# A change to a kernel

A Trainium2 kernel in raw Bass. Each change is traced through the code before it is run; then its result is given, and at the end why.

## The inputs

From the reference program:

~~~python
kernel_name = 'mk_macaron_d2_jaxref_r8_c2bab6'
~~~

The reference program's inputs, by name, type and shape:

~~~text
L0_attn_x: float32 [4, 1024, 128]
L0_attn_qkv_w: float32 [384, 128]
L0_attn_qkv_b: float32 [384]
L0_attn_proj_w: float32 [128, 128]
L0_attn_proj_b: float32 [128]
L0_ffn_W_r: float32 [128, 128]
L0_ffn_W_k: float32 [128, 128]
L0_ffn_W_v: float32 [128, 128]
L0_ffn_mu_r: float32 [128]
L0_ffn_mu_k: float32 [128]
L1_attn_Wq: float32 [128, 128]
L1_attn_bq: float32 [128]
L1_attn_Wk: float32 [128, 128]
L1_attn_bk: float32 [128]
L1_attn_Wv: float32 [128, 128]
L1_attn_bv: float32 [128]
L1_attn_Wo: float32 [128, 128]
L1_attn_bo: float32 [128]
L1_ffn_norm_scale: float32 [128]
L1_ffn_w_router: float32 [8, 128]
L1_ffn_w_up: float32 [8, 512, 128]
L1_ffn_w_down: float32 [8, 128, 256]
~~~

## The kernel

This version passes the check below. Parts that the changes do not touch are left out, as marked.

~~~python
from contextlib import ExitStack
import numpy as np
import concourse.bass as bass
from concourse import mybir
F32 = mybir.dt.float32
BF16 = mybir.dt.bfloat16
I32 = mybir.dt.int32
U32 = mybir.dt.uint32
ALU = mybir.AluOpType
ACT_FN = mybir.ActivationFunctionType
AX_X = mybir.AxisListType.X
P = 128
BATCH, SEQ, DIM = 4, 1024, 128
TOKENS = BATCH * SEQ
TILES = TOKENS // P
TPB = SEQ // P
BANK = 512
TPG = BANK // P
GROUPS = TILES // TPG
HEADS, HD = 16, 8
VW = HD + 1
EXPERTS, TOPK, HIDDEN = 8, 2, 256
LN_EPS, RMS_EPS = 1e-5, 1e-6
GUESS = float(0x5F3759DF)
HALVES = 2
HALF = TILES // HALVES
HALF_GROUPS = GROUPS // HALVES
# ... lines 28 to 30 left out
SLOT_TILES = HALF * TOPK + EXPERTS - 1
SLOTS = SLOT_TILES * P
UNIT = 2
UNITS = (SLOT_TILES + UNIT - 1) // UNIT
NG, NB, AHEAD, RING = 4, 2, 3, 8
# ... lines 36 to 46 left out
PAIRS = HEADS // 2
HPG = 4
HEAD_GROUPS = HEADS // HPG
# ... lines 50 to 62 left out
L_LAG, L_START, NQ, NS, NST = HEAD_GROUPS, 1, 3, 8, 3
# ... lines 64 to 71 left out
        self.count, self.use, self.after, self.count_at = [0] * 8, {}, {}, {}
    def fill(self, key, bank):
        self.use[key] = (bank, self.count[bank])
# ... lines 75 to 77 left out
        self.after[stage] = list(self.count)
def attention_queries(b):
    yield OTHER, ("norm", b, 0)
    for half in range(HALVES):
# ... lines 82 to 93 left out
    for half in range(HALVES):
# ... lines 95 to 150 left out
def side_mixes(first, last):
    out = []
    for j in range(first, last, 2):
        out += after_each_other(side_mix(j), side_mix(j + 1), 2)
    return out
def after_each_other(first, second, lag):
    first, second = list(first), list(second)
    out = first[:lag]
    first = first[lag:]
    while first or second:
        out += first[:1] + second[:1]
        first, second = first[1:], second[1:]
    return out
def route_part(r, part, tiles):
    g = range(part * HALF_GROUPS // 2, (part + 1) * HALF_GROUPS // 2)
# ... lines 166 to 171 left out
def route_slots(r):
    for c in range(TOPK):
# ... lines 174 to 179 left out
def transfers(kind, r):
    return [(kind, r, at, c) for at in range(HALF) for c in range(TOPK)]
def plan_start(k):
# ... lines 183 to 185 left out
    side = [(kind, g) for kinds in (("mn",), ("mt",), ("mk", "mr"), ("mv",), ("ms",)) for g in (2, 3) for kind in kinds]
    later = [("x_stats", g) for g in range(4, GROUPS)]
    for _, piece in attention_queries(0):
        k.start.append(piece)
        if piece[0] == "norms" and later:
            k.start.append(later.pop(0))
        elif piece[0] == "split":
            k.start.append(side.pop(0))
# ... lines 194 to 197 left out
    for piece in k.start:
        if piece[0] in MIX_BANKS:
            k.banks.fill((piece[0], 0, piece[1]), MIX_BANKS.index(piece[0]) + 4 * (piece[1] == 1))
        elif key := bank_key(piece):
            k.banks.fill(key, 4 + ring % 4)
            ring += 1
    k.banks.end("start")
def plan_attention(k):
    k.true_after = {}
    works, k.a_plan, k.a_sums = [], [], []
    begin = {0: [list(attention_queries(1)) + list(attention_maxima(1))]}
    for b in range(2, BATCH):
        mixed = ("factors", b * TPB, (b + 1) * TPB)
        begin.setdefault(FIRST_AT[b], []).append(side_mixes(2 * b - FIRST_MIXES, 2 * b - FIRST_MIXES + 2) + [(OTHER, mixed)])
    done, next_batch = set(), 2
    for b in range(1, BATCH):
        begin.setdefault(STEPS_PER_BATCH * (b - 1) + A_LAG + 1, []).append(list(attention_values(b)))
    scatters = []
    for n in range(len(A_STEPS) + A_LAG):
# ... lines 217 to 222 left out
        if b < BATCH and {("max", b - 1), ("val", b - 1, 1, 1), ("factors", b * TPB, (b + 1) * TPB)} <= done:
            begin.setdefault(n + 1, []).append(list(attention_queries(b)) + list(attention_maxima(b)))
            next_batch += 1
        for piece in out:
            if piece[0] == "stats" and piece[2] == HALVES - 1:
                b = piece[1]
                mix = [(OTHER, ("factors", b * TPB, (b + 1) * TPB))]
                mix += side_mixes(FIRST_MIXES + 2 * b, FIRST_MIXES + 2 * b + 2)
                begin.setdefault(n + 1, []).append(mix)
        if ("ms", FIRST_MIXES + HALF_GROUPS - 1) in out:
            routes = list(route_part(0, 0, HALF)) + list(route_part(0, 1, 0)) + list(route_slots(0))
# ... lines 234 to 240 stand in the diff
        if n >= A_LAG and A_STEPS[n - A_LAG][3] == TPB - 1:
            sums = A_STEPS[n - A_LAG][:3]
            works.insert(0, list(attention_divide(*sums)))
        k.a_plan.append(out)
        k.a_sums.append(sums)
    k.a_left = works
    assert [work[0][1] for work in works] == [("div", BATCH - 1, HEAD_GROUPS - 1, HALVES - 1)] and not scatters, (works, scatters)
    order = [piece for out in k.a_plan for piece in out]
    for b in range(1, BATCH):
        assert any(("max", b) in out for out in k.a_plan[:STEPS_PER_BATCH * b])
# ... lines 251 to 253 left out
    for piece in [p for out in k.a_plan for p in out]:
        if key := bank_key(piece):
            k.banks.fill(key, AUX)
# ... lines 257 to 264 left out
    if piece[0] in MIX_BANKS:
        return (piece[0], 1, piece[1])
    if piece[0] in ("xt", "norms", "bound", "max", "div", "turn", "proj"):
        return piece
    if piece[0] in ("lxt", "lz", "lv", "lkt", "lstate", "ldiv", "lturn", "lproj", "rext", "rscore", "rcount"):
        return piece
    return None
def plan_linear(k):
    works, k.l_plan, k.l_sums = [], [], []
    first, second = k.l_more, list(linear_prepare(1))
# ... lines 275 to 289 stand in the diff
    def fill(pieces):
        nonlocal ring
        for piece in pieces:
            if key := bank_key(piece):
                k.banks.fill(key, (6, 7)[ring % 2])
                ring += 1
    fill(k.l_first)
    for n in range(len(L_STEPS) + L_LAG):
        before, state, sums = [], None, None
        if n < len(L_STEPS):
            g, c, gr = L_STEPS[n]
            if (c, gr) == (L_START, 0):
# ... lines 302 to 305 left out
                if g + 2 < GROUPS:
                    ahead = list(linear_prepare(g + 2))
                    works.append(ahead)
                    before.append(("lnorm", g + 2))
# ... lines 310 to 320 left out
        if n >= L_LAG and L_STEPS[n - L_LAG][2] == HEAD_GROUPS - 1:
            sums = (n - L_LAG) // HEAD_GROUPS
            works.insert(0, list(linear_finish(sums)))
        extra = later.get(n, []) + scatters[:1]
        scatters = scatters[1:]
        if routes:
            extra.append(routes.pop(0)[1])
        if ("lstats", HALF_GROUPS - 1) in out:
            routes += list(route_part(2, 0, HALF)) + list(route_part(2, 1, 0)) + list(route_slots(2))
        if ("lstats", HALF_GROUPS + 1) in out:
            routes += list(route_part(3, 0, TPB))
        if ("rplace", 2) in extra:
            scatters = transfers("scat", 2)
        fill(extra)
        k.l_plan.append((before, state, out, extra))
        k.l_sums.append(sums)
    k.l_left = [piece for work in works for _, piece in work] + [piece for _, piece in routes] + scatters
# ... lines 338 to 340 left out
def plan_loop(k, r):
    slots = [[] for _ in range(2 * (UNITS + 3))]
    for g in range(HALF_GROUPS):
        slots[5 + 2 * g].append(("keep", r, g))
    works = []
    if r == 0:
        works = k.a_left + [[(OTHER, ("factors", TILES - TPB, TILES - TPG))] + list(side_mix(SIDE_MIXES - 2))]
# ... lines 348 to 375 stand in the diff
        assert order.index(("mx", SIDE_MIXES - 1)) > max(order.index((kind, SIDE_MIXES - 2)) for kind in ("mk", "mr"))
    assert not works and (r != 2 or ("rweight", 3) in [piece for one in slots for piece in one])
    plan = [(slots[2 * u], slots[2 * u + 1]) for u in range(UNITS + 3)]
    k.e_plan[r] = plan
    for u in range(UNITS + 3):
        first, second = plan[u]
        if u < UNITS:
            k.banks.fill(("egt", r, u), 0)
        for piece in first:
            if key := bank_key(piece):
                k.banks.fill(key, SIDE_BANK)
        if 0 <= u - 1 < UNITS:
            for i in range(unit_width(u - 1)):
                k.banks.fill(("eup", r, u - 1, i), 2 + 2 * ((u - 1) % 2) + i)
        for piece in second:
            if key := bank_key(piece):
                k.banks.fill(key, SIDE_BANK)
        if 0 <= u - 2 < UNITS:
            k.banks.fill(("eht", r, u - 2), 6)
        if 0 <= u - 3 < UNITS:
            k.banks.fill(("edown", r, u - 3), 7)
def all_banks_free(E, k, stage):
    for bank in range(8):
# ... lines 399 to 432 left out
def dve_norm_factors(V, k, tiles=slice(0, TILES)):
    var = k.var[:, tiles]
    dve_need(V, k, k.moments_done)
    dve_then(V, k, V.tensor_scalar(var, k.moments[:, tiles, 1], LN_EPS, None, ALU.add))
    k.factors_done = dve_inverse_root(V, k, k.rstd[:, tiles], var, k.bits[:, tiles], k.part[:, tiles], k.fix[:, tiles])
# ... lines 438 to 444 left out
def pe_turn_group(T, k, key, source):
    bank, n = k.use[key]
# ... lines 447 to 451 left out
def sp_load(S, k, t):
    tiles = t["x"].rearrange("(n p) c -> p n c", p=P)
    for g in range(GROUPS):
        at = slice(g * TPG, (g + 1) * TPG)
# ... lines 456 to 466 left out
def pool_load(G, k):
    G.memset(k.ones_f[:, :], 1.0)
    G.memset(k.zeros[:, :], 0.0)
    pair = float(np.frombuffer(np.array([0x3F80, 0x3F80], np.uint16).tobytes(), np.float32)[0])
# ... lines 471 to 484 left out
    b, at = g // 2, (g % 2) * BANK
    bank, n = k.use[kind, 0, g]
# ... lines 487 to 535 left out
        bank, n = k.use[kind, 0, g]
# ... lines 537 to 540 left out
        bank, n = k.use[kind, 0, g]
# ... lines 542 to 552 left out
        b, at = g // 2, (g % 2) * BANK
        bank, n = k.use[kind, 0, g]
# ... lines 555 to 557 left out
        bank, n = k.use[kind, 0, g]
# ... lines 559 to 561 left out
        bank, n = k.use[kind, 0, g]
# ... lines 563 to 568 left out
        bank, n = k.use["mv", 0, g]
# ... lines 570 to 574 left out
def pe_side_mix(T, k):
    d, w = k.mix, k.const["mix_w"]
    def side(piece):
        kind, j = piece[0], piece[1] if len(piece) > 1 else None
        if kind not in MIX_BANKS:
            return
        key = (kind, 1, j)
        bank, n = k.use[key]
        if kind == "mt":
            T.wait_ge(k.mix_xn, FIRST_MIXES + j + 1)
            pe_turn_group(T, k, key, lambda i: side_areas(k, j)[0][:, i, :])
            return
        if n:
            T.wait_ge(k.free[bank], n)
        if kind == "mk":
            T.wait_ge(k.mix_inputs, j + 1)
            T.matmul(k.ps[:, bank, :], w[:, 1, :], d.mixed_k, start=True, stop=True).then_inc(k.full[bank], 1)
        elif kind == "mr":
            T.wait_ge(k.mix_inputs, j + 1)
            for i in range(TPG):
                instruction = T.matmul(k.ps[:, bank, i * P:(i + 1) * P], d.mixed_r[:, i * P:(i + 1) * P], w[:, 0, :],
                                       start=True, stop=True)
            instruction.then_inc(k.full[bank], 1)
        elif kind == "mv":
            T.wait_ge(k.mix_act, FIRST_MIXES + j + 1)
            for i in range(TPG):
                instruction = T.matmul(k.ps[:, bank, i * P:(i + 1) * P], side_areas(k, j)[1][:, i * P:(i + 1) * P], w[:, 2, :],
                                       start=True, stop=True)
            instruction.then_inc(k.full[bank], 1)
# ... lines 604 to 606 left out
    def side(piece):
        kind, j = piece[0], piece[1] if len(piece) > 1 else None
        if kind == "factors":
            dve_norm_factors(V, k, slice(piece[1], piece[2]))
        if kind not in ("mn", "mt", "mx", "mk", "mv", "ms"):
            return
        at = (j % 2) * BANK
        xt = d.xt[:, j // 2 % 2, :]
        bank, n = k.use.get((kind, 1, j), (None, None))
        if kind == "mn":
            dve_normalise(V, k, side_group(j), side_areas(k, j)[0], k.mix_xn)
        elif kind == "mt":
            V.wait_ge(k.full[bank], n + 1)
            V.tensor_copy(xt[:, 1 + at:1 + at + BANK], k.ps[:, bank, :]).then_inc(k.free[bank], 1)
        elif kind == "mx":
            V.wait_ge(k.mix_diff, j + 1)
            if j:
                r_bank, r_n = k.use["mr", 1, j - 1]
                V.wait_ge(k.full[r_bank], r_n + 1)
            V.scalar_tensor_tensor(d.mixed_k, d.difference, mus[:, 1:2], xt[:, at:at + BANK], ALU.mult, ALU.add)
            V.scalar_tensor_tensor(d.mixed_r[:, :], d.difference, mus[:, 0:1], xt[:, at:at + BANK], ALU.mult,
                                   ALU.add).then_inc(k.mix_inputs, 1)
        elif kind == "mk":
            V.wait_ge(k.full[bank], n + 1)
            V.tensor_scalar(side_areas(k, j)[1], k.ps[:, bank, :], 0.0, 0.5, ALU.max, ALU.mult).then_inc(k.free[bank], 1)
        elif kind == "mv":
            V.wait_ge(k.full[bank], n + 1)
            V.scalar_tensor_tensor(side_areas(k, j)[3], side_areas(k, j)[2], 1.0, k.ps[:, bank, :], ALU.add,
                                   ALU.mult).then_inc(k.free[bank], 1)
        elif kind == "ms":
            V.wait_ge(k.mix_added, FIRST_MIXES + j + 1)
            dve_statistics(V, k, side_group(j))
# ... lines 639 to 641 left out
    def side(piece):
        if piece[0] == "mr":
            j = piece[1]
            bank, n = k.use["mr", 1, j]
            A.wait_ge(k.full[bank], n + 1)
            A.activation(side_areas(k, j)[2], k.ps[:, bank, :], ACT_FN.Tanh, scale=0.5).then_inc(k.free[bank], 1)
# ... lines 648 to 650 left out
    def side(piece):
        kind, j = piece[0], piece[1] if len(piece) > 1 else None
        if kind == "md":
            at = (j % 2) * BANK
            xt = d.xt[:, j // 2 % 2, :]
            bank, n = k.use["mt", 1, j]
            G.wait_ge(k.free[bank], n + 1)
            G.tensor_tensor(d.difference, xt[:, 1 + at:1 + at + BANK], xt[:, at:at + BANK],
                            ALU.subtract).then_inc(k.mix_diff, 1)
        elif kind == "mk":
            bank, n = k.use["mk", 1, j]
            G.wait_ge(k.free[bank], n + 1)
            act = side_areas(k, j)[1]
            G.tensor_tensor(act, act, act, ALU.mult).then_inc(k.mix_act, 1)
        elif kind == "mv":
            bank, n = k.use["mv", 1, j]
            G.wait_ge(k.free[bank], n + 1)
            g = side_group(j)
            xg = k.x[:, g * TPG:(g + 1) * TPG, :].rearrange("p t c -> p (t c)")
            G.tensor_tensor(xg, xg, side_areas(k, j)[3], ALU.add).then_inc(k.mix_added, 1)
# ... lines 671 to 752 left out
    side = pe_attention_side(T, k)
    for piece in k.start:
# ... lines 755 to 758 left out
def pe_attention(T, k):
    d = k.attn
    side = pe_attention_side(T, k)
    T.wait_ge(k.a_filled, 1)
    def scores(n, b, group, half, kt):
# ... lines 764 to 766 left out
        for e in range(2):
            i = 2 * n + e
            if i >= 3:
                T.wait_ge(k.a_exp, i - 2)
            pair = 2 * group + e
# ... lines 772 to 776 left out
    def weighted_sums(n, b, group, half, kt):
        T.wait_ge(k.a_exp, 2 * n + 2)
# ... lines 779 to 795 left out
        for piece in k.a_plan[n]:
# ... lines 797 to 808 left out
    for i, (pair, qt, s, half) in enumerate(TRUE_TURNS):
# ... lines 810 to 818 left out
    for i, (pair, qt, s, half) in enumerate(TRUE_TURNS):
# ... lines 820 to 831 left out
        bank, n = k.use.get(bank_key(piece), (None, None))
# ... lines 833 to 944 left out
    side = dve_attention_side(V, k)
    for piece in k.start:
# ... lines 947 to 953 left out
def dve_attention(V, k):
    d = k.attn
    side = dve_attention_side(V, k)
# ... lines 957 to 960 left out
    for n in range(len(A_STEPS) + A_LAG):
        for piece in k.a_plan[n]:
# ... lines 963 to 972 left out
    for piece in k.start:
# ... lines 974 to 988 left out
def act_attention(A, k):
# ... lines 990 to 993 left out
    for n in range(len(A_STEPS) + A_LAG):
        for e in range(2 if n < len(A_STEPS) else 0):
# ... lines 996 to 998 left out
            A.activation(d.probs[:, n % A_PROBS, 2 * e * BANK:2 * (e + 1) * BANK],
                         k.ps[:, banks[0]:banks[1] + 1, :].rearrange("p a n -> p (a n)"), ACT_FN.Exp,
                         scale=HD ** -0.5).then_inc(k.a_exp, 1)
        for piece in k.a_plan[n]:
# ... lines 1003 to 1008 left out
def act_blanks(A, k):
    d = k.attn
    A.wait_ge(k.pool_filled, 1)
    for n in range(2):
        for s in range(2):
            half = slice(s * STACK + 32, (s + 1) * STACK)
            rows = d.stack[n][half, 1, :, :].rearrange("p r t -> p (r t)").bitcast(F32)
            A.activation(rows, k.pair[half, 0:1].broadcast_to([32, PAIRS * SEQ // 2]), ACT_FN.Copy).then_inc(k.a_blank, 1)
def pool_attention_side(G, k):
    d = k.attn
    def side(piece):
        kind, b = piece[0], piece[1] if len(piece) > 1 else None
        if kind == "rot" and piece[3] == piece[4] == 1:
            i = piece[2]
            bank, n = k.use[piece[:4]]
            G.wait_ge(k.free[bank], n + 1)
            if 4 * b + i >= 2:
                G.wait_ge(k.a_parts, 4 * b + i - 1)
            G.tensor_tensor(d.roped[:, i % 2, :], d.t_cos[:, :], d.t_sin[:, :], ALU.add).then_inc(k.a_roped, 1)
        elif kind == "proj":
            g = HALVES * b + piece[2]
            bank, n = k.use[piece]
            G.wait_ge(k.free[bank], n + 1)
            xg = k.x[:, g * TPG:(g + 1) * TPG, :]
            bias = k.const["attn_rows"][:, 1, :][:, None, :].broadcast_to([P, TPG, DIM])
            G.tensor_tensor(xg, xg, bias, ALU.add).then_inc(k.a_added, 1)
    return side
def pool_start(G, k):
    side = pool_attention_side(G, k)
    for piece in k.start:
        pool_mix(G, k, piece)
        side(piece)
def pool_attention(G, k):
    side = pool_attention_side(G, k)
# ... lines 1043 to 1052 stand in the diff
def sp_attention(S, k, expert_w):
    d = k.attn
    def write_parts(b, i):
        qk, half = divmod(i, HALVES)
        done = k.a_parts_out[i % 2]
# ... lines 1058 to 1065 left out
    def stack_parts(b, qk):
        for row, slot in enumerate(ROW_SLOTS[qk]):
            for s in range(2):
                source = k.dram["parts"][b % 2, qk, s, slot:slot + 2].rearrange("k (d r) t -> (k d) (r t)", r=PAIRS)
                rows = slice(s * STACK + 16 * row, s * STACK + 16 * (row + 1))
# ... lines 1071 to 1073 left out
    for b in range(BATCH):
        for i in range(4):
            qk, half = divmod(i, HALVES)
# ... lines 1077 to 1086 left out
        bank, n = k.use["max", b]
# ... lines 1088 to 1096 left out
    for slots in k.dram["slots"]:
        S.dma_start(slots.rearrange("(n p) c -> p n c", p=P), zero).then_inc(k.slots_zero, 16)
# ... lines 1099 to 1102 left out
def pe_route(T, k):
    d = k.moe
    def side(piece):
        kind, r = piece[0], piece[1] if len(piece) > 1 else 0
        if kind == "rext":
            g = piece[2]
            T.wait_ge(k.e_xr, HALF_GROUPS * r + g + 1)
            pe_turn_group(T, k, piece, lambda i: d.xr[:, r % 2, g * TPG + i, :])
        elif kind == "rscore":
            g = piece[2]
            x_bank, x_n = k.use["rext", r, g]
            T.wait_ge(k.free[x_bank], x_n + 1)
            if (r, g) == (0, 0):
                T.wait_ge(k.router_ready, 1)
            bank, n = k.use[piece]
            if n:
                T.wait_ge(k.free[bank], n)
            for i in range(TPG):
                instruction = T.matmul(k.ps[:, bank, i * EXPERTS:(i + 1) * EXPERTS], d.xrt[:, g % 2, i * P:(i + 1) * P],
                                       k.router[:, :], start=True, stop=True)
            instruction.then_inc(k.full[bank], 1)
        elif kind == "rcount":
            bank, n = k.use[piece]
            T.wait_ge(k.e_both, r + 1)
            if n:
                T.wait_ge(k.free[bank], n)
            flat = d.both[:, :, :].rearrange("p t e -> p (t e)")
            T.matmul(k.ps[:, bank, 0:ROUTES], k.before[:, :], flat, start=True, stop=True)
            T.matmul(k.ps[:, bank, ROUTES:2 * ROUTES], k.ones_bf[:, :], flat, start=True,
                     stop=True).then_inc(k.full[bank], 1)
    return side
def dve_route(V, k):
# ... lines 1135 to 1140 left out
    def side(piece):
        kind, r = piece[0], piece[1] if len(piece) > 1 else 0
        half, s = r % 2, r % 2
        bank, n = k.use.get(piece, (None, None))
# ... lines 1145 to 1155 left out
        elif kind == "rnorm":
            if r >= 2 and piece[2] == 0:
                V.wait_ge(k.e_scattered[half], 16 * HALF * TOPK * (r // 2))
# ... lines 1159 to 1169 left out
        elif kind == "rtop":
# ... lines 1171 to 1173 left out
            if c == 0:
                last, last_n = k.use["rscore", r, HALF_GROUPS - 1]
                V.wait_ge(k.free[last], last_n + 1)
            then(V.tensor_reduce(d.top[:, c, :], source[:, :, :], AX_X, ALU.max))
            then(V.tensor_tensor(d.key[:, :, :], source[:, :, :], bc(d.top[:, c, :]), ALU.is_equal))
            then(V.tensor_tensor(d.key[:, :, :], d.key[:, :, :], rev, ALU.mult))
            then(V.tensor_reduce(d.pick[:, :], d.key[:, :, :], AX_X, ALU.max))
# ... lines 1181 to 1195 left out
        elif kind == "rscan":
            bank, n = k.use["rcount", r]
            then(V.tensor_tensor(d.count[:, :], d.running[:, :, HALF - 1], d.base[:, :, 0], ALU.subtract))
# ... lines 1199 to 1202 left out
            then(V.tensor_tensor(d.first[:, :], d.ends[:, :], d.tiles[:, :], ALU.subtract))
            then(V.tensor_scalar(d.first[:, :], d.first[:, :], float(P), None, ALU.mult))
            then(V.tensor_tensor(d.first[:, :], d.first[:, :], d.base[:, :, 0], ALU.subtract))
            then(V.tensor_tensor(d.base[:, :, :], d.base[:, :, :], d.first[:, :, None].broadcast_to([P, EXPERTS, HALF]),
# ... lines 1207 to 1210 left out
        elif kind == "rplace":
            for c in range(TOPK):
                then(V.tensor_tensor(d.key[:, :, :], d.place[:, :, :], d.hot[c][:, :, :], ALU.mult))
                then(V.tensor_reduce(d.slot_f[:, :, c], d.key[:, :, :], AX_X, ALU.add))
# ... lines 1215 to 1233 left out
        elif kind == "cadd":
            at = piece[2]
            t = half * HALF + at
            dve_need(V, k, k.weights_done)
            V.wait_ge(k.e_back[at % RING], 16 * TOPK * (HALF // RING * r + at // RING + 1))
            then(V.scalar_tensor_tensor(k.x[:, t, :], k.back[:, at % RING, 0, :], d.weight[:, s, at, 0:1], k.x[:, t, :],
                                        ALU.mult, ALU.add))
            V.scalar_tensor_tensor(k.x[:, t, :], k.back[:, at % RING, 1, :], d.weight[:, s, at, 1:2], k.x[:, t, :],
                                   ALU.mult, ALU.add).then_inc(k.e_merged, 1)
        elif kind == "cstat":
            g = piece[2]
# ... lines 1245 to 1251 stand in the diff
    def side(piece):
        kind, r = piece[0], piece[1] if len(piece) > 1 else 0
        half, s = r % 2, r % 2
        bank, n = k.use.get(piece, (None, None))
        if kind == "rext":
            g = piece[2]
            A.wait_ge(k.full[bank], n + 1)
            A.activation(d.xrt[:, g % 2, :], k.ps[:, bank, :], ACT_FN.Copy).then_inc(k.free[bank], 1)
        elif kind == "rweight":
            A.wait_ge(k.e_gap, r + 1)
            if r in BY_EXP:
                A.activation(d.gap[:, :], d.gap[:, :], ACT_FN.Exp).then_inc(k.e_gap_act, 1)
            else:
                A.activation(d.gap[:, :], d.gap[:, :], ACT_FN.Tanh, scale=0.5).then_inc(k.e_gap_act, 1)
        elif kind == "keep":
            g = piece[2]
            A.wait_ge(k.e_xr, HALF_GROUPS * (r + 1))
            for at in range(g * TPG, (g + 1) * TPG):
                t = half * HALF + at
                instruction = A.activation(k.x[:, t, :], k.x[:, t, :], ACT_FN.Identity, scale=d.keep[:, s, 0, at:at + 1],
                                           bias=d.keep[:, s, 1, at:at + 1])
            instruction.then_inc(k.e_kept, 1)
    return side
def pool_route(G, k):
    d = k.moe
    def side(piece):
        kind, r = piece[0], piece[1] if len(piece) > 1 else 0
        half, s = r % 2, r % 2
        if kind == "scat":
            at, c = piece[2:]
            if (at, c) == (0, 0):
                G.wait_ge(k.e_slots, r + 1)
                G.wait_ge(k.slots_zero, 16 * HALVES)
                if r >= 2:
                    for u in range(NG):
                        G.wait_ge(k.e_gather[u], 16 * UNITS // NG * (r - 1))
            if c == 0 and at % TPG == 0:
                G.wait_ge(k.e_xr, HALF_GROUPS * r + at // TPG + 1)
            G.indirect_dma_start(out=k.dram["slots"][half],
                                 out_offset=bass.IndirectOffsetOnAxis(ap=d.slot[:, s, at, c:c + 1], axis=0),
                                 in_=d.xr[:, s, at, :], in_offset=None).then_inc(k.e_scattered[half], 16)
        elif kind == "gath":
            at, c = piece[2:]
            if (at, c) == (0, 0):
                for u in range(NG):
                    G.wait_ge(k.e_store[u], 16 * UNITS // NG * (r + 1))
            if c == 0 and HALF * r + at >= RING:
                G.wait_ge(k.e_merged, HALF * r + at - RING + 1)
            G.indirect_dma_start(out=k.back[:, at % RING, c, :], out_offset=None, in_=k.dram["results"][half],
                                 in_offset=bass.IndirectOffsetOnAxis(ap=d.slot[:, s, at, c:c + 1], axis=0)
                                 ).then_inc(k.e_back[at % RING], 16)
    return side
def sp_route(S, k, result):
    def side(piece):
        kind, r = piece[0], piece[1] if len(piece) > 1 else 0
        if kind == "out":
            half, g = r % 2, piece[2]
            at = slice((half * HALF_GROUPS + g) * TPG, (half * HALF_GROUPS + g + 1) * TPG)
            S.wait_ge(k.e_merged, HALF * r + (g + 1) * TPG)
            S.dma_start(result[:, at, :], k.x[:, at, :]).then_inc(k.result_out, 16)
# ... lines 1312 to 1314 left out
    V.tensor_copy(k.before[:, :], k.const["before"][:, :])
    V.tensor_scalar(k.router[:, :], k.const["router"][:, :], k.const["norm_scale"][:, 0:1], None,
                    ALU.mult).then_inc(k.router_ready, 1)
def pe_loop(T, k, r):
    d = k.loop
    sides = (pe_route(T, k), pe_side_mix(T, k), pe_linear_side(T, k), pe_attention_side(T, k))
    def side(piece):
        for one in sides:
            one(piece)
# ... lines 1324 to 1327 left out
    def turn(u):
        bank, n = k.use["egt", r, u]
        T.wait_ge(k.e_gather[u % NG], 16 * loads_through(r, u))
        if n:
            T.wait_ge(k.free[bank], n)
        for i in range(unit_width(u)):
            instruction = T.transpose(k.ps[:, bank, i * P:(i + 1) * P], k.moe.gathered[:, u % NG, i, :], k.ident[:, :])
# ... lines 1335 to 1345 left out
        bank, n = k.use["eht", r, u]
# ... lines 1347 to 1355 left out
    def down(u):
        h_bank, h_n = k.use["eht", r, u]
        bank, n = k.use["edown", r, u]
# ... lines 1359 to 1362 left out
        if loads_through(r, u) > 1:
            T.wait_ge(k.e_store[u % NG], 16 * (loads_through(r, u) - 1))
# ... lines 1365 to 1370 left out
    for u in range(UNITS + 3):
        first, second = k.e_plan[r][u]
        if u < UNITS:
# ... lines 1374 to 1377 left out
        for piece in first:
            side(piece)
        if 0 <= u - 1 < UNITS:
            up(u - 1)
        for piece in second:
            side(piece)
        if 0 <= u - 2 < UNITS:
            turn_hidden(u - 2)
        if 0 <= u - 3 < UNITS:
            down(u - 3)
def loads_through(r, u):
    return UNITS // NG * r + u // NG + 1
def dve_loop(V, k, r):
    d = k.loop
    sides = (dve_route(V, k), dve_side_mix(V, k), dve_linear_side(V, k), dve_attention_side(V, k))
    def side(piece):
        for one in sides:
            one(piece)
    def turn(u):
        bank, n = k.use["egt", r, u]
# ... lines 1398 to 1401 left out
    def hidden(u):
        V.wait_ge(k.e_silu, SLOT_TILES * r + u * UNIT + unit_width(u))
        for i in range(unit_width(u)):
            bank, n = k.use["eup", r, u, i]
            V.tensor_tensor(d.h[:, u % NB, i, :], k.ps[:, bank, 0:HIDDEN], d.silu[:, u % NB, i, :],
                            ALU.mult).then_inc(k.free[bank], 1)
    for u in range(UNITS + 3):
        first, second = k.e_plan[r][u]
        if u < UNITS:
            turn(u)
        for piece in first:
            side(piece)
        if 0 <= u - 1 < UNITS:
            hidden(u - 1)
        for piece in second:
            side(piece)
def act_loop(A, k, r):
    d = k.loop
    sides = (act_route(A, k), act_side_mix(A, k), act_linear_side(A, k))
    def side(piece):
        for one in sides:
            one(piece)
    def silu(u):
        for i in range(unit_width(u)):
            bank, n = k.use["eup", r, u, i]
# ... lines 1427 to 1429 left out
        bank, n = k.use["eht", r, u]
# ... lines 1431 to 1434 left out
    def down(u):
        bank, n = k.use["edown", r, u]
        A.wait_ge(k.full[bank], n + 1)
        width = unit_width(u)
        A.activation(d.y[:, u % NG, 0:width, :].rearrange("p i c -> p (i c)"), k.ps[:, bank, 0:width * DIM],
                     ACT_FN.Copy).then_inc(k.free[bank], 1)
    for u in range(UNITS + 3):
        first, second = k.e_plan[r][u]
        for piece in first:
            side(piece)
        if 0 <= u - 1 < UNITS:
            silu(u - 1)
        for piece in second:
            side(piece)
        if 0 <= u - 2 < UNITS:
# ... lines 1450 to 1463 stand in the diff
    slots, results = (k.dram[name][r % 2].rearrange("(n p) c -> p n c", p=P) for name in ("slots", "results"))
    def load(u):
        if loads_through(r, u) > 1:
            before = ("egt", r, u - NG) if u >= NG else ("egt", r - 1, u + UNITS - NG)
            bank, n = k.use[before]
            S.wait_ge(k.full[bank], n + 1)
        S.dma_start(k.moe.gathered[:, u % NG, 0:unit_width(u), :],
                    slots[:, u * UNIT:u * UNIT + unit_width(u), :]).then_inc(k.e_gather[u % NG], 16)
    def store(u):
        bank, n = k.use["edown", r, u]
        S.wait_ge(k.free[bank], n + 1)
        S.dma_start(results[:, u * UNIT:u * UNIT + unit_width(u), :],
                    d.y[:, u % NG, 0:unit_width(u), :]).then_inc(k.e_store[u % NG], 16)
    S.wait_ge(k.e_scattered[r % 2], 16 * HALF * TOPK * (r // 2 + 1))
    if r == 0:
        S.wait_ge(k.mix_added, FIRST_MIXES + SIDE_MIXES - 2)
    if r >= 2:
        for s in range(RING):
            S.wait_ge(k.e_back[s], 16 * TOPK * HALF // RING * (r - 1))
    for u in range(AHEAD):
        load(u)
    for u in range(UNITS + 3):
        first, second = k.e_plan[r][u]
        if u + AHEAD < UNITS:
            load(u + AHEAD)
        for piece in first:
            side(piece)
        if 0 <= u - 3 < UNITS:
            store(u - 3)
        for piece in second:
# ... lines 1494 to 1498 left out
def pe_take(T, k, key):
    bank, n = k.use[key]
# ... lines 1501 to 1503 left out
def pe_linear_side(T, k):
    d, w = k.lin, k.const["lin_w"]
    def take(key):
        return pe_take(T, k, key)
    def side(piece):
# ... lines 1509 to 1527 left out
        elif kind == "lstate":
            gg, c = divmod(g, TPG)
            bank = take(piece)
            for key in (("lkt", gg), ("lv", gg)) if c == 0 else ():
                t_bank, t_n = k.use[key]
                T.wait_ge(k.free[t_bank], t_n + 1)
            for gr in range(HEAD_GROUPS):
                rows, heads = slice(32 * gr, 32 * (gr + 1)), slice(gr * HPG, (gr + 1) * HPG)
                instruction = T.matmul(k.ps[rows, bank, 0:HPG * VW], d.k_tok[:, gg % NQ, c, rows],
                                       d.v[:, gg % NQ, c, heads, :].rearrange("p h c -> p (h c)"), start=True, stop=True)
            instruction.then_inc(k.full[bank], 1)
        elif kind == "ldiv":
# ... lines 1540 to 1545 stand in the diff
                         d.state[:, u % NST, :, :].rearrange("p h c -> p (h c)"), start=True,
                         stop=False).then_inc(k.l_inter, 1)
            T.wait_ge(k.l_sums_out, u + 1)
            for gr in range(HEAD_GROUPS):
                instruction = T.matmul(k.ps[:, bank, gr * HPG * VW:(gr + 1) * HPG * VW],
                                       d.sums[:, u % 2, gr * P:(gr + 1) * P], k.const["head_rows"][:, :],
                                       start=first, stop=first or gr == HEAD_GROUPS - 1)
# ... lines 1553 to 1566 left out
def pe_linear(T, k):
    d = k.lin
    side = pe_linear_side(T, k)
    def take(key):
        return pe_take(T, k, key)
    def scores(n, g, c):
# ... lines 1573 to 1576 left out
        tokens = slice(c * P, (c + 1) * P)
        for gr in range(HEAD_GROUPS):
            bank = take(("lscore", n + gr))
            if gr % 2:
                T.matmul(k.ps[:, bank, :], d.hide[:, :], d.later[:, :, :].rearrange("p j t -> p (j t)"), start=True,
                         stop=False)
        for gr in range(HEAD_GROUPS):
            rows = slice(32 * gr, 32 * (gr + 1))
# ... lines 1585 to 1587 left out
    def weighted_sums(n, g, c, gr):
# ... lines 1589 to 1598 left out
        instruction.then_inc(k.l_av, 1)
# ... lines 1600 to 1602 left out
    for piece in k.l_first:
        side(piece)
    for n in range(len(L_STEPS) + L_LAG):
        before, state, after, extra = k.l_plan[n]
        for piece in before:
# ... lines 1608 to 1612 left out
        for piece in after:
            side(piece)
        for piece in extra:
            route(piece)
        if n >= L_LAG:
            weighted_sums(n - L_LAG, *L_STEPS[n - L_LAG])
    for piece in k.l_left:
# ... lines 1620 to 1626 left out
        bank, n = k.use.get(bank_key(piece), (None, None))
# ... lines 1628 to 1686 left out
    side = dve_linear_side(V, k)
    for bank in L_OUT:
# ... lines 1689 to 1694 left out
    for piece in k.l_first:
        side(piece)
    for n in range(len(L_STEPS) + L_LAG):
        before, state, after, extra = k.l_plan[n]
        for piece in before:
# ... lines 1700 to 1708 left out
        for piece in after:
            side(piece)
        for piece in extra:
            route(piece)
    for piece in k.l_left:
        side(piece)
        route(piece)
def act_linear_side(A, k):
    d = k.lin
    def side(piece):
        kind, g = piece[0], piece[1] if len(piece) > 1 else None
        bank, n = k.use.get(bank_key(piece), (None, None))
# ... lines 1721 to 1731 left out
        elif kind == "lexp":
# ... lines 1733 to 1737 left out
        elif kind == "lln":
# ... lines 1739 to 1754 left out
def act_linear(A, k):
    d = k.lin
    side, route = act_linear_side(A, k), act_route(A, k)
    A.wait_ge(k.l_v_one, 1)
    for piece in k.l_first:
        side(piece)
    for n in range(len(L_STEPS) + L_LAG):
        before, _, after, extra = k.l_plan[n]
        for piece in before:
# ... lines 1764 to 1768 left out
        for piece in after:
            side(piece)
        for piece in extra:
            route(piece)
        if k.l_sums[n] is not None:
            u = k.l_sums[n]
            A.wait_ge(k.l_av, HEAD_GROUPS * (u + 1))
            A.activation(d.sums[:, u % 2, :], k.ps[:, L_OUT[u % 2], :], ACT_FN.Copy).then_inc(k.l_sums_out, 1)
    for piece in k.l_left:
# ... lines 1778 to 1781 left out
    def side(piece):
        kind, g = piece[0], piece[1] if len(piece) > 1 else None
        if kind == "lmask" and piece[2] == 0:
            j = HPG - 1
            G.wait_ge(k.l_q, g + 1)
            G.tensor_scalar(d.qz[:, g % NQ, :, j, :], d.q[:, g % NQ, :].rearrange("p (t c) -> p t c", t=TPG),
                            k.const["head_in_four"][:, j:j + 1], None, ALU.mult).then_inc(k.l_masked[1], 1)
        elif kind == "lproj":
            bank, n = k.use[piece]
            G.wait_ge(k.free[bank], n + 1)
            xg = k.x[:, g * TPG:(g + 1) * TPG, :]
            G.tensor_tensor(xg, xg, k.const["lin_rows"][:, 1, :][:, None, :].broadcast_to([P, TPG, DIM]),
                            ALU.add).then_inc(k.l_added, 1)
        elif kind == "lstate":
            u = g
            bank, n = k.use[piece]
            G.wait_ge(k.free[bank], n + 1)
            total = d.total[:, u % NST, :].rearrange("p (j c) -> p j c", j=HPG)[:, None, :, :].broadcast_to([P, HEAD_GROUPS, HPG, VW])
            G.tensor_tensor(d.state[:, (u + 1) % NST, :, :].rearrange("p (g j) c -> p g j c", j=HPG), total,
                            k.const["own_block"][:, :].rearrange("p (g j c) -> p g j c", g=HEAD_GROUPS, j=HPG),
                            ALU.mult).then_inc(k.l_state, 1)
    return side
def pool_linear(G, k):
    side, route = pool_linear_side(G, k), pool_route(G, k)
    for piece in k.l_first:
        side(piece)
        route(piece)
    for n in range(len(L_STEPS) + L_LAG):
        before, state, after, extra = k.l_plan[n]
# ... lines 1811 to 1816 stand in the diff
        route(piece)
class Stage:
    def __init__(self, nc, ctx, name):
        self.nc, self.ctx, self.name = nc, ctx, name
    def sbuf(self, name, shape, dtype=F32):
        return self.ctx.enter_context(self.nc.sbuf_tensor(f"{self.name}_{name}", shape, dtype))
# ... lines 1823 to 1832 left out
def mix_areas(k):
# ... lines 1834 to 1840 left out
    m.side = [[gathered[:, 0, :], gathered[:, 1, :], xrt[:, 0, :], xrt[:, 1, :]], [k.room[i][:, 0, :] for i in range(4)]]
    for own in m.side:
        own[0] = own[0].rearrange("p (t c) -> p t c", t=TPG)
# ... lines 1844 to 1867 left out
def experts_buffers(nc, ctx):
    d = Stage(nc, ctx, "moe")
    N8, N2, E8 = [P, HALF, EXPERTS], [P, HALF, TOPK], [P, EXPERTS, HALF]
    d.root_var, d.root, d.root_part, d.root_fix = (d.sbuf(n, [P, 2, HALF]) for n in ("root_var", "root", "root_part", "root_fix"))
    d.root_bits = d.sbuf("root_bits", [P, 2, HALF], I32)
    d.keep = d.sbuf("keep", [P, HALVES, 2, HALF])
    d.xr, d.xrt = d.sbuf("xr", [P, HALVES, HALF, DIM]), d.sbuf("xrt", [P, 2, BANK])
    d.score, d.key, d.scored2 = (d.sbuf(n, N8) for n in ("score", "key", "scored2"))
    d.hot = [d.sbuf(n, N8) for n in ("hot1", "hot2")]
    d.top, d.pick, d.gap = d.sbuf("top", [P, 2, HALF]), d.sbuf("pick", [P, HALF]), d.sbuf("gap", [P, HALF])
    d.weight, d.both = d.sbuf("weight", [P, HALVES, HALF, TOPK]), d.sbuf("both", N8, BF16)
    d.total, d.running, d.base = (d.sbuf(n, E8) for n in ("total", "running", "base"))
    d.count, d.tiles, d.first, d.ends = (d.sbuf(n, [P, EXPERTS]) for n in ("count", "tiles", "first", "ends"))
    d.count_i = d.sbuf("count_i", [P, EXPERTS], I32)
    d.place, d.slot_f = d.sbuf("place", N8), d.sbuf("slot_f", N2)
    d.slot = d.sbuf("slot", [P, HALVES, HALF, TOPK], U32)
    d.ended, d.expert = d.sbuf("ended", [P, SLOT_TILES, EXPERTS]), d.sbuf("expert", [P, SLOT_TILES])
    d.offsets = d.sbuf("offsets", [P, HALVES, SLOT_TILES], I32)
    d.gathered = d.sbuf("gathered", [P, NG, UNIT, DIM])
# ... lines 1887 to 1905 left out
    d.hide, d.later = d.sbuf("hide", [P, P], BF16), d.sbuf("later", [P, HPG, P], BF16)
# ... lines 1907 to 1916 left out
def macaron_kernel(nc, t):
    k = Kernel()
    with ExitStack() as ctx:
        def sbuf(name, shape, dtype=F32):
            return ctx.enter_context(nc.sbuf_tensor(name, shape, dtype))
        def signal(name):
            return ctx.enter_context(nc.semaphore(name))
# ... lines 1924 to 1931 left out
        k.before, k.ones_bf, k.same_head = (sbuf(n, [P, P], BF16) for n in ("before_bf", "ones_bf", "same_head_bf"))
        k.pair = sbuf("pair", [P, 1])
# ... lines 1934 to 1942 left out
        with ExitStack() as early:
            k.cos, k.sin = (k.moe.xr[:, 0, i * TPB:(i + 1) * TPB, :].rearrange("p t c -> p (t c)") for i in range(2))
            k.attn = attention_buffers(nc, early, k)
            k.stack.append(early.enter_context(nc.sbuf_tensor("stack1", [P, 2, PAIRS, SEQ], BF16)))
        with ExitStack() as late:
            k.lin = linear_buffers(nc, late, k)
            k.loop = loop_buffers(nc, late, k.lin.scores, k.lin.heads_out)
            k.back = late.enter_context(nc.sbuf_tensor("moe_back", [P, RING, TOPK, DIM], F32))
        mix_areas(k)
        k.dram = {
            "parts": nc.dram_tensor("qk_parts", [2, 2, 2, SLOT_COUNT, STACK, SEQ], BF16, kind="Internal").ap(),
            "maxima": nc.dram_tensor("row_maxima", [BATCH, 2, P, P], BF16, kind="Internal").ap(),
            "slots": [nc.dram_tensor(f"slots{h}", [SLOTS, DIM], F32, kind="Internal").ap() for h in range(HALVES)],
            "results": [nc.dram_tensor(f"results{h}", [SLOTS, DIM], F32, kind="Internal").ap() for h in range(HALVES)],
        }
        k.free, k.full = signals("bank_free", 8), signals("bank_full", 8)
        k.dve_step, k.dve_steps, k.dve_waited = signal("dve_step"), 0, 0
# ... lines 1960 to 1967 left out
        k.a_filled, k.a_xn, k.a_square, k.a_kof, k.a_shift, k.a_sums_out, k.a_exp, k.a_score, k.a_pv = (
# ... lines 1969 to 1974 left out
        k.e_xr, k.e_both, k.e_gap, k.e_gap_act, k.e_slots, k.e_offsets, k.e_silu, k.e_kept, k.e_merged = (
            signal("e_" + n) for n in ("xr", "both", "gap", "gap_act", "slots", "offsets", "silu", "kept", "merged"))
        k.e_gather, k.e_store, k.e_back = signals("e_gather", NG), signals("e_store", NG), signals("e_back", RING)
        k.e_scattered, k.slots_zero, k.result_out = signals("e_scattered", HALVES), signal("slots_zero"), signal("result_out")
        k.l_xn, k.l_k, k.l_q, k.l_inter, k.l_state, k.l_av, k.l_sums_out, k.l_zero_out, k.l_v_one = (
# ... lines 1980 to 1983 left out
        k.use = k.banks.use
        plan_start(k)
        plan_attention(k)
        k.e_plan = {}
        plan_loop(k, 0)
        plan_loop(k, 1)
        k.banks.end("loop1")
# ... lines 1991 to 1999 stand in the diff
            def _(T):
                pe_start(T, k)
                pe_attention(T, k)
                for r in range(ROUNDS):
                    pe_loop(T, k, r)
# ... lines 2005 to 2007 left out
            def _(V):
# ... lines 2009 to 2017 left out
                for piece in k.e_last:
# ... lines 2019 to 2030 left out
            def _(G):
# ... lines 2032 to 2043 left out
                for piece in k.e_last:
                    route(piece)
            @block.sync
            def _(S):
# ... lines 2048 to 2052 left out
                for piece in k.e_last:
# ... lines 2054 to 2058 left out
def constants():
# ... lines 2060 to 2067 left out
    own = (head[:, None] == ar(HEADS)[None, :]).astype(np.float32)
    f = np.float32
    return {
# ... lines 2071 to 2076 left out
        "own_block": np.repeat(own, HD + 1, axis=1).astype(f),
# ... lines 2078 to 2119 left out
~~~

## The check

Each version is built for the chip and then run in the instruction-level simulator with its race detector on. The run must end, and the outputs must be finite and agree with the reference within bounds. A version can fail by a data race, a semaphore race, a deadlock, NaN or inf, wrong values, a read of memory that it has not written, or a refusal by the build. The simulator fills memory that was never written with NaN and refuses most reads of bytes that still belong to an earlier tile. The race detector takes semaphore waits and drains, with what follows from them, as order. Queue order serves between TensorE's matmuls and transposes, except in the row-tile case below; on another engine it does not order a compute instruction's write after an earlier compute instruction's read, whatever the distance. It also counts as data races, when nothing orders them, two engines on one PSUM bank and 32-partition quadrant, reads included; two matmuls from different row tiles of one tiling mode into one bank and quadrant; and two Pool instructions in which different Q7 cores both read or both write the same 16 partitions, the cores being counted from each operand's start partition. A wait on an engine's compute instruction covers its earlier compute instructions. Most reads of SBUF or PSUM bytes last written under another tensor's name are refused, padding included.

## Change 1, to the kernel above

~~~diff
--- before.py
+++ after.py
@@ -234,7 +234,7 @@
             begin.setdefault(n + 1, []).append(routes)
         if ("ms", SIDE_MIXES - 3) in out:
             begin.setdefault(n + 1, []).append(list(route_part(1, 0, TPB)))
-        if scatters:
+        if scatters and n % 2 == 0:
             out.append(scatters.pop(0))
         if ("rplace", 0) in out:
             scatters = transfers("scat", 0)
@@ -275,15 +275,23 @@
     k.l_first = []
     for i in range(max(len(first), len(second))):
         k.l_first += [piece for _, piece in first[i:i + 1] + second[i:i + 1]]
-    gathers = transfers("gath", 1)
-    k.l_first = k.l_first[:4] + [piece for i, own in enumerate(k.l_first[4:]) for piece in [own] + gathers[i:i + 1]]
-    gathers = gathers[len([piece for piece in k.l_first if piece[0] == "gath"]):]
-    later = {n: [piece] for n, piece in enumerate(gathers)}
-    for at in range(HALF):
-        later.setdefault(3 + 2 * at, []).append(("cadd", 1, at))
-    for g in range(HALF_GROUPS):
-        later.setdefault(4 + 2 * (g * TPG + TPG - 1), []).append(("cstat", 1, g))
-    later.setdefault(5 + 2 * (HALF - 1), []).append(("lfac", 1))
+    gathers = transfers("gath", 0)[UNITS:] + transfers("gath", 1)
+    early = TPG * TOPK * (UNITS // (TPG * TOPK) + 1) - UNITS
+    k.l_first = k.l_first[:4] + gathers[:early] + k.l_first[4:]
+    gathers = gathers[early:]
+    later = {}
+    for i in range(UNITS // TOPK, HALF * HALVES):
+        r, at = divmod(i, HALF)
+        pair = gathers[TOPK * (i - (UNITS + early) // TOPK):][:TOPK] if i >= (UNITS + early) // TOPK else []
+        n = 0
+        for j, piece in enumerate(pair):
+            n = 9 * (TOPK * (i - (UNITS + early) // TOPK) + j) // 5
+            later.setdefault(n, []).append(piece)
+            n += 4
+        later.setdefault(n, []).append(("cadd", r, at))
+        if at % TPG == TPG - 1:
+            later.setdefault(n + 1, []).append(("cstat", r, at // TPG))
+            later.setdefault(n + 2, []).append(("lfac", r, at // TPG))
     routes, scatters = [], []
     ahead = None
     ring = 0
@@ -348,28 +356,32 @@
     elif r == 2:
         works = [list(route_part(3, 1, TPB)) + list(route_slots(3))]
     else:
-        slots[0].extend(transfers("gath", r - 1))
-        for at in range(HALF):
-            n = 6 + at * 3 // 2
+        for u, piece in enumerate(transfers("gath", r - 1)[:UNITS]):
+            slots[2 * u].append(piece)
+        for at in range(UNITS // TOPK):
+            n = 4 * at + 5
             slots[n].append(("cadd", r - 1, at))
             if at % TPG == TPG - 1:
                 slots[n + 1].append(("cstat" if r == 1 else "out", r - 1, at // TPG))
+                if r == 1:
+                    slots[n + 2].append(("lfac", 0, at // TPG))
+                    slots[n + 3].append(("lnorm", at // TPG))
         if r == 1:
-            slots[8 + HALF * 3 // 2].append(("lfac", 0))
             k.l_more = sorted(linear_prepare(0), key=lambda one: one[1][0] not in ("lxt", "lz", "lv"))
+    scatters = []
     for n, out in enumerate(slots):
         if r == 0 or r == 2:
             out += turn_of(works, 4)
+            out += scatters if n == len(slots) - 1 else scatters[:1]
+            scatters = scatters[1:]
             if ("stats", BATCH - 1, HALVES - 1) in out:
                 works.insert(1, [(OTHER, ("factors", TILES - TPG, TILES))] + list(side_mix(SIDE_MIXES - 1)))
             if ("ms", SIDE_MIXES - 1) in out:
                 works.append(list(route_part(1, 1, TPB)) + list(route_slots(1)))
             if ("rplace", r + 1) in out:
-                out += transfers("scat", r + 1)
-        elif r == 1 and n > 8 + HALF * 3 // 2:
-            if ("lnorm", 0) not in [piece for one in slots for piece in one]:
-                out += [("lnorm", 0), ("lnorm", 1)]
-            elif k.l_more[0][1][0] not in ("lexp", "lln") or n >= 2 * (UNITS + 1):
+                scatters = transfers("scat", r + 1)
+        elif r == 1 and ("lnorm", 0) in [piece for one in slots[:n] for piece in one]:
+            if k.l_more[0][1][0] not in ("lexp", "lln") or n >= 2 * (UNITS + 1):
                 out.append(k.l_more.pop(0)[1])
     if r == 0:
         order = [piece for out in slots for piece in out]
@@ -1043,10 +1055,12 @@
     mix, route = pool_side_mix(G, k), pool_route(G, k)
     all_loaded(G, k)
     attention_loaded(G, k)
-    for pieces in k.a_plan:
+    for n, pieces in enumerate(k.a_plan):
         for piece in pieces:
             side(piece)
             mix(piece)
+            if piece[0] == "scat":
+                G.wait_ge(k.a_exp, 2 * n)
             route(piece)
 def parts_out(b, i):
     return b * sum(PARTS_OUT) + (PARTS_OUT[0] if i >= HALVES else 0)
@@ -1245,7 +1259,8 @@
             V.wait_ge(k.e_merged, HALF * r + (g + 1) * TPG)
             dve_statistics(V, k, half * HALF_GROUPS + g)
         elif kind == "lfac":
-            dve_norm_factors(V, k, slice(half * HALF, (half + 1) * HALF))
+            first = half * HALF + piece[2] * TPG
+            dve_norm_factors(V, k, slice(first, first + TPG))
     return side
 def act_route(A, k):
     d = k.moe
@@ -1450,14 +1465,22 @@
             turn_hidden(u - 2)
         if 0 <= u - 3 < UNITS:
             down(u - 3)
+def pool_follow(G, k, r, u, second):
+    key = ("eup", r, u - 1, 0) if second else ("egt", r, u)
+    if key in k.use:
+        bank, n = k.use[key]
+        G.wait_ge(k.full[bank], n + 1)
 def pool_loop(G, k, r):
     sides = (pool_route(G, k), pool_side_mix(G, k), pool_linear_side(G, k), pool_attention_side(G, k))
     def side(piece):
         for one in sides:
             one(piece)
-    for first, second in k.e_plan[r]:
-        for piece in first + second:
-            side(piece)
+    for u, plan in enumerate(k.e_plan[r]):
+        for second, pieces in enumerate(plan):
+            for piece in pieces:
+                if piece[0] in ("gath", "scat"):
+                    pool_follow(G, k, r, u, second)
+                side(piece)
 def sp_loop(S, k, r, result):
     d = k.loop
     side = sp_route(S, k, result)
@@ -1540,6 +1563,9 @@
             u, first = g, g % TPB == 0
             gg, c = divmod(u, TPG)
             bank = take(piece)
+            if u == 0:
+                for stored in k.e_store:
+                    T.wait_ge(stored, 16 * UNITS // NG * HALVES)
             if not first:
                 T.wait_ge(k.l_state, states_before(u))
                 T.matmul(k.ps[:, bank, 0:HEADS * VW], d.q[:, gg % NQ, c * P:(c + 1) * P],
@@ -1811,6 +1837,8 @@
         for piece in before + ([state] if state else []) + after:
             side(piece)
         for piece in extra:
+            if piece[0] in ("gath", "scat") and n > L_LAG + 1:
+                G.wait_ge(k.l_av, n - L_LAG - 1)
             route(piece)
     for piece in k.l_left:
         side(piece)
@@ -1991,9 +2019,11 @@
         plan_linear(k)
         plan_loop(k, 2)
         plan_loop(k, 3)
-        k.e_last = [(("gath", 3, at, c)) for at in range(HALF) for c in range(TOPK)]
-        k.e_last += [piece for at in range(HALF)
-                     for piece in [("cadd", 3, at)] + ([("out", 3, at // TPG)] if at % TPG == TPG - 1 else [])]
+        left = range(UNITS // TOPK, HALF * HALVES)
+        k.e_last = [("gath", HALVES + i // HALF, i % HALF, c) for i in left for c in range(TOPK)]
+        for i in left:
+            r, at = HALVES + i // HALF, i % HALF
+            k.e_last += [("cadd", r, at)] + ([("out", r, at // TPG)] if at % TPG == TPG - 1 else [])
         result = t["out"].rearrange("(n p) c -> p n c", p=P)
         with nc.Block() as block:
             @block.tensor
~~~

### Trace

**Step 1. The hunks.**
1. `plan_attention`: one round-0 scatter per even step.
2. `plan_linear`: round 0's last gathers and all of round 1's; `cadd`, `cstat` and a per-group `lfac` spread over steps.
3. `plan_loop`: 20 gathers, one per unit; `cadd`s, `lfac`/`lnorm` inside loop 1; scatters one per slot, the rest in the last slot.
4. `pool_attention`: wait on `k.a_exp`.
5. `lfac`: a slice of four tiles.
6. `pool_follow`/`pool_loop`: wait on `k.full`.
7. `ldiv`, u = 0: PE waits on all `k.e_store`.
8. `pool_linear`: wait on `k.l_av`.
9. `k.e_last`: 44 gathers, 22 `cadd`s, outs.

**Step 2. Constants.** TILES = 32, HALF = 16, TPG = 4, HALF_GROUPS = 4, SLOT_TILES = 32 + 7 = 39, UNITS = 20, UNITS // NG = 5, RING = 8. The slots list has 46 entries.

**Step 3. Attention scatters (hunks 1, 4).** Thirty-two scatters on even steps span 63 steps. Do they fit before `assert ... not scatters`? If a step is (batch, head group, half, tile), there are 4·4·2·8 = 256 steps plus A_LAG. Round 0's route starts after `("ms", FIRST_MIXES + HALF_GROUPS - 1)`, a mix after batch 1, so somewhat past step 128. Room exists if the route's `rplace` comes by about step 190; the piece counts are left out, so this stays open.
The wait `2 * n` asks for the exps of steps 0..n-1, two each. ACT at n-1 needs Pool pieces only from earlier steps, which Pool issued already. A scatter past step 256 would ask for more than the 512 exps.

**Step 4. Gathers in loop 1 (hunk 3).** Gather index i sits in slot 2i; tile `at` has indices 2at and 2at+1, the second in slot 4at+2. Its `cadd` is in slot 4at+5: tile 0 at 5, tile 3 at 17, tile 9 at 41, all below 46. Does the ring block? Tile 8 (slot 32) waits `e_merged >= 1`, met at slot 5. Tile 9 waits for 2, met at slot 9. No cycle forms. The first gather's wait, `16 * 5 * (r + 1)` on every `e_store`, is met by the previous round's stores, which SP issues before.
For group 0: `cstat` 18, `lfac` 19, `lnorm` 20. For group 1: 34, 35, 36. Each follows its producer on DVE.

**Step 5. `l_more` popping.** Pops now start at slot 21 instead of 34. Could `k.l_more[0]` find an empty list? The sort puts `lxt`, `lz`, `lv` first; a following `lexp` or `lln` stops pops until slot 42, as before. The body of `linear_prepare` is left out; if `lexp` heads the remainder, four pops at 42..45 match the old limit.
Linear buffers written earlier reuse attention memory. The `cadd` before `lnorm` waits on `e_back`, hence on Pool's gather, hence on every round-0 store, hence on ACT's and PE's last round-0 `down`. Every attention access on those queues precedes it.

**Step 6. `pool_follow` (hunk 6).** For a first part it waits for `egt` of u, which PE issues before the first pieces; for a second part, `eup` of u-1, issued before the second pieces. Units past the end have no key, so no wait follows. Only PE increments `k.full`, so the wait cannot be met by other increments.

**Step 7. Scatters in loops 0 and 2.** `rplace` at slot n sets the list, released from n+1, the remainder at slot 45. A placement in slot 45 itself would lose them, because the release line precedes the assignment. Loop 2 has only half a `route_part` plus `route_slots`; loop 0 has a divide chain, one mix chain and half a route. Slot 45 looks unlikely, though `turn_of` is left out. The next loop's `e_scattered` wait then receives all 32.

**Step 8. Linear schedule (hunk 2).** `early` = 8·(2+1) − 20 = 4: tiles 10 and 11 of round 0 go in `l_first`, and 40 gathers remain. For i = 10, 11 the `cadd`s land at n = 0, with `cstat` 1 and `lfac` 2. For i = 12: gathers at 0 and 1, `cadd` at 5. For i = 15: gathers at 10 and 12, `cadd` 16, `lfac` 18. For i = 19: 25, 27, 31, `lfac` 33. For i = 31: 68, 70, 74, `lfac` 76.
With 16 steps per group, `lnorm` g+2 comes at 16g+4: 4, 20, 36, 52, 68, 84. The `lfac`s are at 2, 18, 33, 47, 61, 76. Every one precedes.

**Step 9. Delayed reads.** May route 2 overwrite `d.slot[:, 0]` or `d.weight[:, 0]` while round 0 uses them? Route 2 starts after `("lstats", 3)`, well after `cadd` (0, 15) at 16, which waited for its gathers; `cstat` then makes DVE wait on `e_merged` 16, which closes the weight reads too. Round 1's last `cadd` is at 74; route 3 starts after `lstats` 5, around step 96 or later. The `x` rows read by `cadd` follow ACT's `keep`, through down, store and gather.

**Step 10. Lost ordering (hunk 7).** The old schedule made DVE wait for all round-1 stores at step 3 through `cadd` (1, 0). That moves to n = 31. The loop buffers share `lin.scores` and `lin.heads_out`. PE now waits for 16·5·2 = 160 on each `e_store` before `ldiv` 0, whose result precedes a write of the divided heads. Writes to `scores` came before the old wait as well, so the stored `y` plausibly lies in `heads_out`; `loop_buffers` itself is left out. SP's stores do not need that PE instruction, so no deadlock follows.

**Step 11. `l_av` (hunk 8).** Step n waits for n−5 increments, all from PE steps up to n−1. The maximum is 126 of 128. No hang.

**Step 12. Tail (hunk 9).** Gather (2, 10) waits `e_merged >= 35`; loop 3 leaves 42. Gather (3, 2) waits 43, met by `cadd` (2, 10) on DVE, whose gather is earlier on Pool. Group outs are 2 in loop 3 and 6 in the tail, eight as before. In loop 2 SP waits `e_back >= 64`, round 0's count; in loop 3, 128. Both are complete by then.

**Step 13. Operands.** `lfac` slices stay inside `[P, TILES]` arrays, and `lfac` follows its `cstat` by `dve_need(V, k, k.moments_done)`. No new tensor arises.

**Step 14. Forecast.** No printed line produces a failure. The open risks are the build assertion on the attention scatters and the unseen buffer layout. The riskiest new access is the write of `heads_out` over `y`, closed by `T.wait_ge(stored, 16 * UNITS // NG * HALVES)`. A pass is expected.

Verdict before the run: it passes the check (chance of passing: 71 in 100).

### Result

The version passed the check. It also gave the right result on a Trainium2 chip.

## Why change 1 passed

A near version failed with a data race:

~~~text
RaceCondition: Single-core race (core 0)
WRITE(lin_heads_out) without proper synchronization with prior op READ(lin_heads_out) that updates e_store0 to 160, but this WRITE only waited on e_store0 >= 144. The prior op is SDMA packets on HWDGE queue of SP (qSPDynamicHW) engines 0,1,2,3,4,5,6,7,8,9,10,11,12,13,14,15 (#209 on engine 0).
Prior Instruction I-22973 :  SP DMACopy wait:S[bank_free7]>=194 out=[dt.float32@results1_set+524288:[[128, 128], [16384, 2], [1, 128]]] in=[dt.float32@lin_heads_out_set:[[1024, 128], [128, 2], [1, 128]]] queue=qSPDynamicHW mode=Copy oob_is_err=True cce_op=AluOpType.bypass single_packet=False ant_dge_precooked=True  update:S[e_store0]+=16
[cut]
~~~

From that version to this one:

~~~diff
--- before.py
+++ after.py
@@ -1564,4 +1564,7 @@
             gg, c = divmod(u, TPG)
             bank = take(piece)
+            if u == 0:
+                for stored in k.e_store:
+                    T.wait_ge(stored, 16 * UNITS // NG * HALVES)
             if not first:
                 T.wait_ge(k.l_state, states_before(u))
~~~

The easiest break was memory shared between `d.y` and the linear stage. `loop_buffers(nc, late, k.lin.scores, k.lin.heads_out)` reuses linear buffers, and the message shows a store reading `lin_heads_out`, so the output tiles lie there.

Before the change, `cadd` (1, 0) at step 3 followed a gather that waits for every round-1 store. The new schedule moves it to step 20, so it no longer guards the first write of divided heads. The added lines under `if u == 0:` do: PE waits for 16·5·2 = 160 on each `e_store` before `ldiv` 0 completes.

The near version lacks only those lines. Its write had 144 where the store I-22973 brings `e_store0` to 160. That store starts at 524288 = 32·16384 elements, so it is unit 16, the last of round 1 on that semaphore. The 144 likely comes from `down`: `16 * (loads_through(r, u) - 1)` is 16·9 for unit 16. The printed part of the message does not name the writer; likely it is the DVE result of `ldiv`, in left-out lines.

The rule is the checker's: the write must be ordered after the store's read, here by the wait for the store's full increment. The DMA page agrees that only the full count means completion.

The trace in hindsight. Step 10 decided it: it found the lost ordering and the wait that replaces it, and the near run confirms its guess that `y` lies in `heads_out`.

False in step 10: "That moves to n = 31". For i = 16 the gathers have indices 8 and 9; 9·9//5 = 16, plus 4 gives 20. Step 31 belongs to (1, 3).

False in step 7: "one mix chain". Loop 0 holds two, `side_mix(SIDE_MIXES - 2)` in `works` and `side_mix(SIDE_MIXES - 1)` inserted after the last `stats`; the conclusion stands.

Loose, though not false, in step 11: "all from PE steps up to n−1". Increment n−5 comes from `weighted_sums` at PE step n−2; the conclusion stands.

The pass settles the open placement of `rplace` in steps 3 and 7, and the early pops of step 5. Steps 3, 5, 7 and 10 rested partly on left-out lines.

To carry over. When a schedule change delays a piece whose wait also guarded a buffer shared between stages, find the first write of that buffer and check that waits before it still reach, on each semaphore of the DMAs reading it, the full count of the last one.
